# A change to a kernel

A Trainium2 kernel in Tile for eight cores. Each change is traced through the code before it is run; then its result is given, and at the end why.

## The inputs

From the reference program:

~~~python
kernel_name = 'mk_adaln_ffn_d2_seqx_r4_14c0d7'
~~~

The reference program's inputs, by name, type and shape, before any split over the cores:

~~~text
x: bfloat16 [8, 256, 256]
cond_8: bfloat16 [8, 8]
L0_cond_W_base: bfloat16 [256, 256]
L0_cond_b_base: bfloat16 [256]
L0_cond_As: bfloat16 [8, 16, 256]
L0_cond_Bs: bfloat16 [8, 256, 16]
L0_ffn_ln_g: bfloat16 [256]
L0_ffn_ln_b: bfloat16 [256]
L0_ffn_aw1: bfloat16 [256, 1024]
L0_ffn_ab1: bfloat16 [1024]
L0_ffn_aw2: bfloat16 [1024, 256]
L0_ffn_ab2: bfloat16 [256]
L0_ffn_gate_w: bfloat16 [256, 6]
L0_ffn_gate_b: bfloat16 [6]
L0_ffn_ew1: bfloat16 [6, 256, 512]
L0_ffn_eb1: bfloat16 [6, 512]
L0_ffn_ew2: bfloat16 [6, 512, 256]
L0_ffn_eb2: bfloat16 [6, 256]
L0_ffn_gens: bfloat16 [4, 256, 256]
L0_ffn_gc_w: bfloat16 [512, 1]
L0_ffn_gc_b: bfloat16 [1]
L1_cond_weight: bfloat16 [8, 256, 256]
L1_cond_mask: bfloat16 [256, 256]
L1_cond_bias: bfloat16 [256]
L1_ffn_router_w: bfloat16 [256, 14]
L1_ffn_rms_w: bfloat16 [14, 256]
L1_ffn_w1: bfloat16 [14, 256, 512]
L1_ffn_w2: bfloat16 [14, 512, 256]
L1_ffn_rms_w_s: bfloat16 [2, 256]
L1_ffn_w1_s: bfloat16 [2, 256, 512]
L1_ffn_w2_s: bfloat16 [2, 512, 256]
~~~

## The kernel

This version passes the check below. Parts that the changes do not touch are left out, as marked.

~~~python
import concourse.bass as bass
import concourse.tile as tile
from concourse import mybir
from concourse.masks import make_identity
from concourse.kernels.custom_comms.mesh import tile_mesh_allgather_device
F32 = mybir.dt.float32
BF = mybir.dt.bfloat16
AF = mybir.ActivationFunctionType
OP = mybir.AluOpType
GROUPS = [list(range(8))]
SQUARINGS = 5
def input_shard_spec():
    return {
        "x": (("core_a", "core_b", "hbm"), None, None),
        "cond_8": (("core_a", "core_b", "hbm"), None),
        "L0_ffn_gens": (("core_a", "core_b"), None, None),
    }
def kernel(tc, ins, outs):
    nc = tc.nc
    out = outs[0]
    ins = {k: v[:] for k, v in ins.items()}
    from contextlib import ExitStack
    with ExitStack() as ctx:
        cst = ctx.enter_context(tc.sbuf_pool(name="cst", bufs=1))
        wrk = ctx.enter_context(tc.sbuf_pool(name="wrk", bufs=2))
        psH = ctx.enter_context(tc.psum_pool(name="psH", bufs=5))
        psO = ctx.enter_context(tc.psum_pool(name="psO", bufs=3))
        psM = psO
        def ct(shape, dt, name):
            return cst.tile(shape, dt, name=name, tag=name)
        ident = ct([128, 128], BF, "ident")
# ... lines 32 to 37 stand in the diff
        g_sb = ct([128, 2, 256], BF, "g_sb")
        nc.sync.dma_start(out=g_sb[:], in_=ins["L0_ffn_gens"][0].rearrange("(c p) f -> p c f", p=128))
        x_sb = ct([128, 2, 256], BF, "x_sb")
        nc.scalar.dma_start(out=x_sb[:], in_=ins["x"][0].rearrange("(c p) f -> p c f", p=128))
        wb_sb = ct([128, 2, 256], BF, "wb_sb")
        nc.sync.dma_start(out=wb_sb[:], in_=ins["L0_cond_W_base"].rearrange("(c p) f -> p c f", p=128))
        as_sb = ct([128, 256], BF, "as_sb")
        nc.scalar.dma_start(out=as_sb[:], in_=ins["L0_cond_As"].rearrange("e r c -> (e r) c"))
        nc.scalar.activation(warm[:], warm[:], AF.Gelu)
        rowsA = ct([128, 128], BF, "rowsA")
        nc.vector.memset(rowsA[:], 0.0)
        rowb = ct([128, 1280], BF, "rowb")
        nc.vector.memset(rowb[:], 0.0)
        rowsB = ct([128, 128], BF, "rowsB")
        nc.vector.memset(rowsB[:], 0.0)
        eb2p = ct([128, 256], BF, "eb2p")
        nc.vector.memset(eb2p[:], 0.0)
        sel0 = ct([128, 128], BF, "sel0")
        nc.vector.memset(sel0[:], 0.0)
        nc.vector.memset(sel0[0:1, :], 1.0)
        bs_sb = ct([128, 2, 8, 16], BF, "bs_sb")
        nc.sync.dma_start(out=bs_sb[:, 0], in_=ins["L0_cond_Bs"][:, 0:128, :].rearrange("e o r -> o e r"))
        nc.scalar.dma_start(out=bs_sb[:, 1], in_=ins["L0_cond_Bs"][:, 128:256, :].rearrange("e o r -> o e r"))
        nc.sync.dma_start(out=rowb[0:1, 0:256], in_=ins["L0_cond_b_base"].unsqueeze(0))
        nc.sync.dma_start(out=rowsA[0:2, :], in_=r2(ins["L0_ffn_ln_g"]))
        nc.sync.dma_start(out=rowsA[2:4, :], in_=r2(ins["L0_ffn_ln_b"]))
        nc.sync.dma_start(out=rowsA[4:12, :], in_=r2(ins["L0_ffn_ab1"]))
        nc.sync.dma_start(out=rowsA[12:14, :], in_=r2(ins["L0_cond_b_base"]))
        gw = ct([128, 2, 6], BF, "gw")
        nc.gpsimd.dma_start(out=gw[:], in_=ins["L0_ffn_gate_w"].rearrange("(c p) e -> p c e", p=128))
        nc.gpsimd.dma_start(out=rowb[0:1, 1024:1030], in_=ins["L0_ffn_gate_b"].unsqueeze(0))
        nc.gpsimd.dma_start(out=rowsB[0:24, :], in_=ins["L0_ffn_eb1"].rearrange("e (c p) -> (e c) p", p=128))
        nc.gpsimd.dma_start(out=eb2p[0:6, :], in_=ins["L0_ffn_eb2"])
        nc.gpsimd.dma_start(out=rowb[0:1, 768:1024], in_=ins["L0_ffn_ab2"].unsqueeze(0))
        cb = ct([128, 8], BF, "cb")
        nc.gpsimd.dma_start(out=cb[:], in_=ins["cond_8"][0].partition_broadcast(128))
        aw1 = ct([128, 2, 1024], BF, "aw1")
        aw2 = ct([128, 8, 256], BF, "aw2")
        ew1 = [ct([128, 2, 512], BF, f"ew1_{e}") for e in range(6)]
        ew2 = [ct([128, 4, 256], BF, f"ew2_{e}") for e in range(6)]
        lw = ct([128, 8, 2, 256], BF, "lw")
        msk = ct([128, 2, 256], BF, "msk")
        w1 = [ct([128, 2, 512], BF, f"w1_{e}") for e in range(16)]
        w2 = [ct([128, 4, 256], BF, f"w2_{e}") for e in range(16)]
        big = []
        for c in range(2):
            big.append((aw1[:, c], ins["L0_ffn_aw1"][c * 128:(c + 1) * 128, :]))
        for c in range(2):
            big.append((aw2[:, 4 * c:4 * c + 4], ins["L0_ffn_aw2"][c * 512:(c + 1) * 512].rearrange("(c p) d -> p c d", p=128)))
        for e in range(6):
            big.append((ew1[e][:], ins["L0_ffn_ew1"][e].rearrange("(c p) h -> p c h", p=128)))
            big.append((ew2[e][:], ins["L0_ffn_ew2"][e].rearrange("(c p) d -> p c d", p=128)))
# ... lines 90 to 92 left out
        for e in range(16):
            s1 = ins["L1_ffn_w1_s"][e] if e < 2 else ins["L1_ffn_w1"][e - 2]
            s2 = ins["L1_ffn_w2_s"][e] if e < 2 else ins["L1_ffn_w2"][e - 2]
            big.append((w1[e][:], s1.rearrange("(c p) h -> p c h", p=128)))
            big.append((w2[e][:], s2.rearrange("(c p) d -> p c d", p=128)))
        DEPTH = 4
        hist = []
        for dst, src in big:
            i_ = nc.sync.dma_start(out=dst, in_=src)
            if len(hist) >= DEPTH:
                tc.add_manual_dep(i_.ins, hist[-DEPTH].ins.name, mybir.DependencyInfo(mybir.DependencyClass.Sync, mybir.DependencyReason.DATA), reason="pace")
            hist.append(i_)
        nc.gpsimd.dma_start(out=rowsB[24:52, :], in_=ins["L1_ffn_rms_w"].rearrange("e (c p) -> (e c) p", p=128))
        nc.gpsimd.dma_start(out=rowsB[52:56, :], in_=ins["L1_ffn_rms_w_s"].rearrange("e (c p) -> (e c) p", p=128))
        rowg = ct([128, 512], BF, "rowg")
        nc.vector.memset(rowg[:], 0.0)
        nc.gpsimd.dma_start(out=rowg[0:1, :], in_=ins["L0_ffn_gc_w"].rearrange("p o -> o p"))
        nc.gpsimd.dma_start(out=rowb[0:1, 256:512], in_=ins["L1_cond_bias"].unsqueeze(0))
        gcb = ct([128, 1], BF, "gcb")
        nc.gpsimd.dma_start(out=gcb[:], in_=ins["L0_ffn_gc_b"].partition_broadcast(128))
        rw = ct([128, 2, 14], BF, "rw")
        nc.gpsimd.dma_start(out=rw[:], in_=ins["L1_ffn_router_w"].rearrange("(c p) e -> p c e", p=128))
        def mm(o, l, r, s, e):
            nc.tensor.matmul(o, lhsT=l, rhs=r, start=s, stop=e)
        def tps(dst, src):
            nc.tensor.transpose(dst, src, ident[:])
        def copy_v(dst, src):
            nc.vector.tensor_copy(dst, src)
        def copy_s(dst, src):
            nc.scalar.copy(dst, src)
        def transpose256(src, name):
            ps = psM.tile([128, 2, 256], BF, name=name, tag="o")
            for c in range(2):
                for m in range(2):
                    tps(ps[:, c, m * 128:(m + 1) * 128], src[:, m, c * 128:(c + 1) * 128])
            return ps
        sc = 2.0 ** -SQUARINGS
        def ew(name, tag=None, bufs=1):
            return cst.tile([128, 2, 2, 256], BF, name=name, tag=tag or name, bufs=bufs)
        def sst(o, a, s, b):
# ... lines 133 to 185 stand in the diff
            nc.vector.tensor_copy(selL[:], E[:].rearrange("p k i (c f) -> p k (i c) f", f=128)[:, :, bass.ds((1 - vtr) * 2 + vch, 1), :].rearrange("p k a f -> p k (a f)"))
# ... lines 187 to 228 stand in the diff
            ts = slice(t * 128, (t + 1) * 128)
            py = psO.tile([128, 256], F32, name=f"py{t}", tag="o")
            for c in range(2):
# ... lines 232 to 237 stand in the diff
            nc.vector.bn_aggr(mv[:], bst[:])
# ... lines 239 to 248 stand in the diff
                tps(pz[:, c, :], z[:, c * 128:(c + 1) * 128])
# ... lines 250 to 255 stand in the diff
            nc.vector.tensor_copy(dst[..., 0:n], src_f32)
            nc.vector.tensor_tensor(out=dst[..., n:2 * n], in0=src_f32, in1=dst[..., 0:n], op=OP.subtract)
        def router_consts():
            ggf = ct([128, 2, 6], F32, "ggf")
            for c in range(2):
# ... lines 261 to 266 stand in the diff
            uf = ct([128, 6], F32, "uf")
            copy_v(uf[:], ps[:, 0:6])
            nc.vector.tensor_tensor(out=uf[:], in0=uf[:], in1=ps[:, 6:12], op=OP.add)
# ... lines 270 to 275 stand in the diff
                for c in range(2):
                    mm(ps[:, k, :], wb_sb[:, c, k * 128:(k + 1) * 128], gg[:, c, :], c == 0, False)
                mm(ps[:, k, :], as_sb[:, k * 128:(k + 1) * 128], uu[:], False, True)
# ... lines 279 to 289 stand in the diff
                    mm(ps[:, j, :], bb[:, c, j, :], gg[:, c, :], c == 0, c == 1)
            for c in range(2):
                mm(ps[:, 2, 0:6], bb[:, c, 2, :], gw[:, c, :], c == 0, False)
# ... lines 293 to 298 stand in the diff
            mv, rstd = S["mv"], S["rstd"]
            pl = psM.tile([128, 12], F32, name=f"pl{t}", tag="o")
            for c in range(2):
                mm(pl[:], xT[:, c, ts], vv[:, c, :], c == 0, c == 1)
            lg = ct([128, 8], F32, f"lg{t}")
            nc.vector.memset(lg[:, 6:8], -1e30)
            tmp = wrk.tile([128, 6], F32, name="ltmp", tag="ltmp")
            nc.vector.tensor_tensor(out=tmp[:], in0=pl[:, 0:6], in1=kk[:, 0, :], op=OP.add)
            nc.vector.tensor_tensor(out=tmp[:], in0=tmp[:], in1=pl[:, 6:12], op=OP.add)
            tm2 = wrk.tile([128, 6], F32, name="ltm2", tag="ltm2")
            nc.vector.tensor_scalar(out=tm2[:], in0=kk[:, 1, :], scalar1=mv[:, 0:1], scalar2=None, op0=OP.mult)
            nc.vector.tensor_tensor(out=tmp[:], in0=tmp[:], in1=tm2[:], op=OP.subtract)
            nc.vector.scalar_tensor_tensor(out=lg[:, 0:6], in0=tmp[:], scalar=rstd[:], in1=kk[:, 2, :], op0=OP.mult, op1=OP.add)
            m8 = wrk.tile([128, 8], F32, name="m8", tag="m8")
            nc.vector.max(m8[:], lg[:])
            d = wrk.tile([128, 1], F32, name="d", tag="d")
# ... lines 315 to 320 stand in the diff
            nc.vector.tensor_scalar(out=ge2[:], in0=lg[:, 0:6], scalar1=m8[:, 1:2], scalar2=w2_[:], op0=OP.is_ge, op1=OP.mult)
            ge1 = wrk.tile([128, 6], F32, name="ge1", tag="ge1")
            nc.vector.tensor_scalar(out=ge1[:], in0=lg[:, 0:6], scalar1=m8[:, 0:1], scalar2=th[:], op0=OP.is_ge, op1=OP.mult)
            wf = ct([128, 6], F32, f"wf{t}")
            nc.vector.tensor_tensor(out=wf[:], in0=ge1[:], in1=ge2[:], op=OP.add)
# ... lines 326 to 380 stand in the diff
            copy_v(cpb[:], ps[:, 0:56])
        cbf = ct([128, 8], F32, "cbf")
        gcbh = ct([128, 1], F32, "gcbh")
        gcB = ct([128, 2, 256], BF, "gcB")
        def gate_consts():
            nc.vector.tensor_scalar(out=gcbh[:], in0=gcb[:], scalar1=0.5, scalar2=None, op0=OP.mult)
            ps = psM.tile([128, 2, 256], F32, name="ps_gc", tag="o")
            mm(ps[:].rearrange("p a b -> p (a b)"), sel0[:], rowg[:], True, True)
            copy_s(gcB[:], ps[:])
        rr = ct([128, 2, 257], BF, "rr")
        def rotation():
            def pr(L, R, name):
                p_ = psH.tile([128, 2, 256], F32, name=name, tag="h")
                for m in range(2):
                    for k in range(2):
                        mm(p_[:, m, :], L(k)[:, m * 128:(m + 1) * 128], R(k), k == 0 and m == 0, k == 1 and m == 1)
                return p_
            r01T = ct([128, 2, 256], BF, "r01T")
            r23 = ct([128, 2, 256], BF, "r23")
            a_ = pr(lambda k: eall[:, 2 + k, :], lambda k: eall[:, k, :], "ps_r01")
# ... lines 401 to 406 stand in the diff
            junk = ct([128, 256], F32, "rgj")
# ... lines 408 to 413 stand in the diff
            junk = wrk.tile([128, 256], F32, name="laj", tag="laj")
            nc.vector.tensor_tensor_reduce(out=junk[:], in0=S["ab"][:], in1=gcB[:, 0, :], scale=0.5, scalar=gcbh[:], op0=OP.mult, op1=OP.add, accum_out=la[:])
            S["la"] = la
        def l0_tail(t):
            S = st[t]
            nb = S["nb"]
            pn = psM.tile([128, 2, 128], BF, name=f"pnT{t}", tag="o")
            for c in range(2):
# ... lines 422 to 427 stand in the diff
            th = wrk.tile([128, 1], F32, name="gth", tag="gth")
# ... lines 429 to 456 stand in the diff
            xh = st[t]["xh"]
            nc.vector.tensor_scalar(out=xs[:, 0, :], in0=xh[:, 0, :], scalar1=cpb[:, k:k + 1], scalar2=None, op0=OP.mult)
            nc.gpsimd.tensor_scalar(out=xs[:, 1, :], in0=xh[:, 1, :], scalar1=cpb[:, k + 1:k + 2], scalar2=None, op0=OP.mult)
            return xs
        def l1_head(t):
            S = st[t]
            py = psM.tile([128, 256], F32, name=f"py1{t}", tag="o")
            for c in range(2):
                mm(py[:], S["x1T"][:, c, :], wbt[:, c, :], c == 0, False)
            mm(py[:], sel0[:], rowb[:, 256:512], False, True)
# ... lines 467 to 477 stand in the diff
            xh = ct([128, 2, 128], BF, f"xh{t}")
# ... lines 479 to 484 stand in the diff
            pl = psM.tile([128, 14], F32, name=f"pl1{t}", tag="o")
            for c in range(2):
                mm(pl[:], xh[:, c, :], rw[:, c, :], c == 0, c == 1)
            sd = wrk.tile([128, 1], F32, name="sd", tag="sd")
            nc.vector.tensor_tensor(out=sd[:], in0=ms[:], in1=rs[:], op=OP.mult)
            lg = ct([128, 16], F32, f"lg1{t}")
            nc.vector.tensor_scalar(out=lg[:, 0:14], in0=pl[:], scalar1=sd[:], scalar2=None, op0=OP.mult)
# ... lines 492 to 501 stand in the diff
            num = wrk.tile([128, 15], F32, name="num", tag="num")
            nc.vector.tensor_scalar(out=num[:], in0=u[:], scalar1=-1.0, scalar2=1.0, op0=OP.mult, op1=OP.add)
            ex = wrk.tile([128, 15], F32, name="ex", tag="ex")
            nc.vector.tensor_tensor(out=ex[:], in0=num[:], in1=den[:], op=OP.mult)
            zs = wrk.tile([128, 1], F32, name="zs", tag="zs")
            nc.vector.reduce_sum(zs[:], ex[:, 0:14], axis=mybir.AxisListType.X)
            s1_ = wrk.tile([128, 1], F32, name="s1_", tag="s1_")
            nc.vector.scalar_tensor_tensor(out=s1_[:], in0=zs[:], scalar=1e-9, in1=ex[:, 14:15], op0=OP.mult, op1=OP.add)
            nc.vector.tensor_scalar(out=s1_[:], in0=s1_[:], scalar1=1.0, scalar2=None, op0=OP.add)
            nc.vector.reciprocal(s1_[:], s1_[:])
            mk = wrk.tile([128, 14], F32, name="mk", tag="mk")
            nc.vector.tensor_scalar(out=mk[:], in0=lg[:, 0:14], scalar1=m8[:, 1:2], scalar2=s1_[:], op0=OP.is_ge, op1=OP.mult)
# ... lines 514 to 567 stand in the diff
~~~

## The check

Each version is built for the chip and then run in the instruction-level simulator with its race detector on. The run must end, and the outputs must be finite and agree with the reference within bounds. A version can fail by a data race, a semaphore race, a deadlock, NaN or inf, wrong values, a read of memory that it has not written, or a refusal by the build. The simulator fills memory that was never written with NaN and refuses most reads of bytes that still belong to an earlier tile. Tile gives a tile its slot at its first write; tiles of one tag take their slots in the order in which the code first writes them, while other ready work may be reordered; a deadlock over slots is found when the kernel is built.

## Change 1, to the kernel above

~~~diff
--- before.py
+++ after.py
@@ -32,6 +32,9 @@
         make_identity(nc, ident[:])
         warm = ct([128, 1], F32, "warm")
         nc.vector.memset(warm[:], 0.0)
+        vp = nc.vector.partition_id()
+        vch = vp % 2
+        vtr = (vp // 2 + 1) % 2
         wer = ct([128, 1], BF, "wer")
         nc.gpsimd.dma_start(out=wer[:], in_=ins["cond_8"][0].unsqueeze(1).to_broadcast([8, 16]).unsqueeze(2))
         r2 = lambda ap: ap.rearrange("(c p) -> c p", p=128)
@@ -133,53 +136,56 @@
             nc.vector.scalar_tensor_tensor(out=o, in0=a, scalar=s, in1=b, op0=OP.mult, op1=OP.add)
         A = ew("A")
         A4 = ew("A4")
-        ident2 = ct([128, 128], BF, "ident2")
         iblk = ct([128, 2, 256], BF, "iblk")
         def expm_start():
             nc.vector.tensor_scalar(out=A[:, :, 0], in0=g_sb[:], scalar1=sc, scalar2=None, op0=OP.mult)
             ps = transpose256(g_sb, "ps_gT")
             nc.vector.tensor_scalar(out=A[:, :, 1], in0=ps[:], scalar1=sc, scalar2=None, op0=OP.mult)
-            nc.vector.tensor_scalar(out=A4[:], in0=A[:], scalar1=4.0, scalar2=None, op0=OP.mult)
-            nc.vector.tensor_scalar(out=ident2[:], in0=ident[:], scalar1=2.0, scalar2=None, op0=OP.mult)
+            nc.vector.tensor_scalar(out=A4[:, :, 0, :], in0=A[:, :, 0, :], scalar1=4.0, scalar2=None, op0=OP.mult)
             nc.gpsimd.memset(iblk[:], 0.0)
             for m in range(2):
                 nc.gpsimd.tensor_copy(iblk[:, m, m * 128:(m + 1) * 128], ident[:])
-        def prod2(X, Ys, name, add1=None):
-            p_ = [[psH.tile([128, 256], F32, name=f"{name}{i}{m}", tag="h") for m in range(2)] for i in range(2)]
-            for k in range(2):
-                for m in range(2):
-                    for i in range(2):
-                        if i == 1 and add1 is not None and k == m:
-                            mm(p_[i][m][:], add1[0], add1[1][:, m, i, :], k == 0, False)
-                        for n, Y in enumerate(Ys):
-                            first = k == 0 and n == 0 and not (i == 1 and add1 is not None and m == 0)
-                            mm(p_[i][m][:], X[:, k, 1 - i, m * 128:(m + 1) * 128], Y[:, k, i, :],
-                               first, k == 1 and n == len(Ys) - 1)
+        def prod(X, Ys, name):
+            p_ = [psH.tile([128, 256], F32, name=f"{name}{m}", tag="h") for m in range(2)]
+            for m in range(2):
+                for k in range(2):
+                    for n, Y in enumerate(Ys):
+                        mm(p_[m][:], X[:, k, 1, m * 128:(m + 1) * 128], Y[:, k, 0, :],
+                           k == 0 and n == 0, k == 1 and n == len(Ys) - 1)
             return p_
+        def twin(X, name):
+            pt = psM.tile([128, 2, 256], BF, name=name, tag="o")
+            for m in range(2):
+                for c in range(2):
+                    tps(pt[:, c, m * 128:(m + 1) * 128], X[:, m, 0, c * 128:(c + 1) * 128])
+            for c in range(2):
+                nc.scalar.copy(X[:, c, 1, :], pt[:, c, :])
         def expm():
-            p_ = prod2(A, [A], "ps_a2")
+            p_ = prod(A, [A], "ps_a2")
             a2 = ew("a2")
             for m in range(2):
-                nc.vector.tensor_copy(a2[:, m, 0, :], p_[0][m][:])
-                nc.scalar.copy(a2[:, m, 1, :], p_[1][m][:])
-            W = cst.tile([128, 2, 2, 256], F32, name="W", tag="W")
-            p_ = prod2(a2, [A4, a2], "ps_y")
-            for i in range(2):
-                sst(W[:, i], a2[:, i], 0.5, A[:, i])
+                nc.vector.tensor_copy(a2[:, m, 0, :], p_[m][:])
+            yield
+            twin(a2, "ps_a2T")
+            W = cst.tile([128, 2, 256], F32, name="W", tag="W")
+            sst(W[:], a2[:, :, 0], 0.5, A[:, :, 0])
+            yield
+            p_ = prod(a2, [A4, a2], "ps_y")
             E = ew("E0", "xe", 2)
             for m in range(2):
-                for i in range(2):
-                    sst(E[:, m, i, :], p_[i][m][:], 1.0 / 24, W[:, m, i, :])
+                sst(E[:, m, 0, :], p_[m][:], 1.0 / 24, W[:, m, :])
+            yield
+            twin(E, "ps_ET")
+            yield
             for s in range(SQUARINGS - 1):
-                p_ = prod2(E, [E], f"ps_s{s}", add1=(ident2[:], E))
+                p_ = prod(E, [E], f"ps_s{s}")
                 nE = ew(f"E{s + 1}", "xe", 2)
                 for m in range(2):
-                    sst(nE[:, m, 0, :], E[:, m, 0, :], 2.0, p_[0][m][:])
-                    nc.scalar.copy(nE[:, m, 1, :], p_[1][m][:])
+                    sst(nE[:, m, 0, :], E[:, m, 0, :], 2.0, p_[m][:])
+                yield
+                twin(nE, f"ps_E{s}T")
                 E = nE
-            vp = nc.vector.partition_id()
-            vch = vp % 2
-            vtr = (vp // 2 + 1) % 2
+                yield
             selL = ct([128, 2, 128], BF, "selL")
             selR = ct([128, 2, 256], BF, "selR")
             q_ = ct([128, 256], F32, "q_")
@@ -187,42 +193,44 @@
             nc.vector.tensor_copy(selR[:], E[:, :, bass.ds(vtr, 1), :].rearrange("p k a f -> p k (a f)"))
             sst(q_[:], E[:].rearrange("p k i f -> p (k i) f")[:, bass.ds(vch * 2 + vtr, 1), :].rearrange("p a f -> p (a f)"), 2.0,
                 iblk[:, bass.ds(vch, 1), :].rearrange("p a f -> p (a f)"))
+            yield
             pl_ = psH.tile([128, 256], F32, name="ps_last", tag="h")
             for k in range(2):
                 mm(pl_[:], selL[:, k, :], selR[:, k, :], k == 0, k == 1)
             emine = ct([128, 256], BF, "emine")
             nc.vector.tensor_tensor(out=emine[:], in0=pl_[:], in1=q_[:], op=OP.add)
             tile_mesh_allgather_device(tc, eall[:], emine[:], "R p f -> S p R f", replica_groups=GROUPS)
+            yield
         eall = ct([128, 8, 256], BF, "eall")
-        expm_start()
         xT = ct([128, 2, 256], BF, "xT")
-        copy_s(xT[:], transpose256(x_sb, "ps_xT")[:])
         wbT = ct([128, 2, 256], BF, "wbT")
-        copy_s(wbT[:], transpose256(wb_sb, "ps_wbT")[:])
         asT = ct([128, 2, 128], BF, "asT")
         bsT = ct([128, 256], BF, "bsT")
-        ps = psM.tile([128, 2, 128], BF, name="ps_as", tag="o")
-        for c in range(2):
-            tps(ps[:, c, :], as_sb[:, c * 128:(c + 1) * 128])
-        copy_s(asT[:], ps[:])
-        ps = psM.tile([128, 2, 128], BF, name="ps_bs", tag="o")
-        for c in range(2):
-            tps(ps[:, c, :], bs_sb[:, c].rearrange("p e r -> p (e r)"))
-        copy_s(bsT[:], ps[:].rearrange("p a b -> p (a b)"))
         wer2 = ct([128, 1], F32, "wer2")
-        nc.scalar.mul(wer2[:], wer[:], 2.0)
         hT = ct([128, 256], BF, "hT")
-        ps = psM.tile([128, 256], F32, name="ps_h", tag="o")
-        for c in range(2):
-            mm(ps[:], asT[:, c, :], xT[:, c, :], c == 0, c == 1)
-        nc.scalar.mul(hT[:], ps[:], wer2[:])
         cpk = ct([128, 16], F32, "cpk")
-        ps = psM.tile([128, 128], BF, name="ps_rowsA", tag="o")
-        tps(ps[:], rowsA[:])
-        copy_v(cpk[:], ps[:, 0:16])
         cpb = ct([128, 56], F32, "cpb")
         nhalf = ct([128, 1], F32, "nhalf")
         nc.vector.memset(nhalf[:], -0.5)
+        def cond_ab():
+            ps = psM.tile([128, 2, 128], BF, name="ps_as", tag="o")
+            for c in range(2):
+                tps(ps[:, c, :], as_sb[:, c * 128:(c + 1) * 128])
+            copy_s(asT[:], ps[:])
+            ps = psM.tile([128, 2, 128], BF, name="ps_bs", tag="o")
+            for c in range(2):
+                tps(ps[:, c, :], bs_sb[:, c].rearrange("p e r -> p (e r)"))
+            nc.scalar.mul(wer2[:], wer[:], 2.0)
+            copy_s(bsT[:], ps[:].rearrange("p a b -> p (a b)"))
+        def cond_h():
+            ps = psM.tile([128, 256], F32, name="ps_h", tag="o")
+            for c in range(2):
+                mm(ps[:], asT[:, c, :], xT[:, c, :], c == 0, c == 1)
+            nc.scalar.mul(hT[:], ps[:], wer2[:])
+        def small_a():
+            ps = psM.tile([128, 128], BF, name="ps_rowsA", tag="o")
+            tps(ps[:], rowsA[:])
+            copy_v(cpk[:], ps[:, 0:16])
         st = [dict(), dict()]
         def l0_head(t):
             S = st[t]
@@ -232,6 +240,7 @@
                 mm(py[:], xT[:, c, ts], wbT[:, c, :], c == 0, False)
             mm(py[:], hT[:, ts], bsT[:], False, False)
             mm(py[:], sel0[:], rowb[:, 0:256], False, True)
+            yield
             bst = wrk.tile([128, 6], F32, name="bst", tag="bst")
             nc.vector.bn_stats(bst[:], py[:])
             mv = ct([128, 2], F32, f"mv{t}")
@@ -239,10 +248,12 @@
             rstd = ct([128, 1], F32, f"rstd{t}")
             nc.vector.tensor_scalar(out=rstd[:], in0=mv[:, 1:2], scalar1=1e-5, scalar2=None, op0=OP.add)
             nc.gpsimd.tensor_tensor(out=rstd[:], in0=rstd[:], in1=nhalf[:], op=OP.pow)
+            yield
             z = wrk.tile([128, 256], BF, name="z", tag="z")
             nc.vector.tensor_scalar(out=z[:], in0=py[:], scalar1=mv[:, 0:1], scalar2=rstd[:], op0=OP.subtract, op1=OP.mult)
             res = ct([128, 256], F32, f"res{t}")
             nc.vector.tensor_tensor(out=res[:], in0=py[:], in1=x_sb[:, t, :], op=OP.add)
+            yield
             pz = psM.tile([128, 2, 128], BF, name=f"pz{t}", tag="o")
             xn = ct([128, 2, 128], BF, f"xn{t}")
             for c in range(2):
@@ -250,6 +261,7 @@
             for c in range(2):
                 nc.vector.tensor_scalar(out=xn[:, c, :], in0=pz[:, c, :], scalar1=cpk[:, c:c + 1], scalar2=cpk[:, 2 + c:3 + c], op0=OP.mult, op1=OP.add)
             S["xn"], S["res"], S["mv"], S["rstd"] = xn, res, mv, rstd
+            yield
         vv = ct([128, 2, 12], BF, "vv")
         kk = ct([128, 3, 6], F32, "kk")
         def hilo(dst, src_f32, n):
@@ -261,6 +273,12 @@
                 nc.vector.tensor_scalar(out=ggf[:, c, :], in0=gw[:, c, :], scalar1=cpk[:, c:c + 1], scalar2=None, op0=OP.mult)
             gg = ct([128, 2, 12], BF, "gg")
             hilo(gg, ggf[:], 6)
+            bb = ct([128, 2, 3, 128], BF, "bb")
+            for c in range(2):
+                nc.gpsimd.tensor_copy(bb[:, c, 0, :], cpk[:, 12 + c:13 + c].to_broadcast([128, 128]))
+                nc.gpsimd.memset(bb[:, c, 1, :], 1.0)
+                nc.gpsimd.tensor_copy(bb[:, c, 2, :], cpk[:, 2 + c:3 + c].to_broadcast([128, 128]))
+            yield
             ps = psM.tile([128, 12], F32, name="ps_u", tag="o")
             for c in range(2):
                 mm(ps[:], bs_sb[:, c].rearrange("p e r -> p (e r)"), gg[:, c, :], c == 0, c == 1)
@@ -270,6 +288,7 @@
             nc.vector.tensor_scalar(out=uf[:], in0=uf[:], scalar1=wer2[:], scalar2=None, op0=OP.mult)
             uu = ct([128, 12], BF, "uu")
             hilo(uu, uf[:], 6)
+            yield
             vf = ct([128, 2, 6], F32, "vf")
             ps = psM.tile([128, 2, 12], F32, name="ps_v", tag="o")
             for k in range(2):
@@ -279,11 +298,7 @@
             copy_v(vf[:], ps[:, :, 0:6])
             nc.vector.tensor_tensor(out=vf[:], in0=vf[:], in1=ps[:, :, 6:12], op=OP.add)
             hilo(vv, vf[:], 6)
-            bb = ct([128, 2, 3, 128], BF, "bb")
-            for c in range(2):
-                nc.gpsimd.tensor_copy(bb[:, c, 0, :], cpk[:, 12 + c:13 + c].to_broadcast([128, 128]))
-                nc.gpsimd.memset(bb[:, c, 1, :], 1.0)
-                nc.gpsimd.tensor_copy(bb[:, c, 2, :], cpk[:, 2 + c:3 + c].to_broadcast([128, 128]))
+            yield
             ps = psM.tile([128, 3, 12], F32, name="ps_k", tag="o")
             for j in range(2):
                 for c in range(2):
@@ -293,6 +308,7 @@
             mm(ps[:, 2, 0:6], sel0[:], rowb[:, 1024:1030], False, True)
             copy_v(kk[:], ps[:, :, 0:6])
             nc.vector.tensor_tensor(out=kk[:, 0:2, :], in0=kk[:, 0:2, :], in1=ps[:, 0:2, 6:12], op=OP.add)
+            yield
         def l0_router(t):
             S = st[t]
             ts = slice(t * 128, (t + 1) * 128)
@@ -315,6 +331,7 @@
             nc.vector.tensor_tensor(out=d[:], in0=m8[:, 0:1], in1=m8[:, 1:2], op=OP.subtract)
             th = wrk.tile([128, 1], F32, name="th", tag="th")
             nc.scalar.activation(th[:], d[:], AF.Tanh, scale=0.5)
+            yield
             w2_ = wrk.tile([128, 1], F32, name="w2_", tag="w2_")
             nc.vector.tensor_scalar(out=w2_[:], in0=th[:], scalar1=-0.5, scalar2=0.5, op0=OP.mult, op1=OP.add)
             ge2 = wrk.tile([128, 6], F32, name="ge2", tag="ge2")
@@ -326,55 +343,69 @@
             wp = ct([128, 128], BF, f"wp{t}")
             nc.gpsimd.memset(wp[:], 0.0)
             copy_v(wp[:, 0:6], wf[:])
+            yield
             pwT = psM.tile([128, 128], BF, name=f"pwT{t}", tag="o")
             tps(pwT[:], wp[:])
             wT = ct([128, 128], BF, f"wT{t}")
             copy_v(wT[:], pwT[:])
             S["wf"], S["wT"] = wf, wT
+            yield
         def gelu_chunks(hh, p_, cols, j0, n):
             for j in range(n):
                 nc.scalar.activation(hh[:, j0 + j, :], p_[:, j, :], AF.Gelu, bias=cols[:, j:j + 1])
-        def l0_abel(t):
+        def l0_ffn(t):
             S = st[t]
             xn = S["xn"]
             ah = wrk.tile([128, 8, 128], BF, name="ah", tag="ah")
-            for q in range(2):
-                p_ = psH.tile([128, 4, 128], F32, name=f"pah{t}{q}", tag="h")
-                for j in range(4):
-                    hc = q * 4 + j
-                    for c in range(2):
-                        mm(p_[:, j, :], aw1[:, c, hc * 128:(hc + 1) * 128], xn[:, c, :], c == 0, c == 1)
-                gelu_chunks(ah, p_, cpk[:, 4 + q * 4:8 + q * 4], q * 4, 4)
-            pa = psO.tile([128, 256], F32, name=f"pa{t}", tag="o")
-            for hc in range(8):
-                mm(pa[:], ah[:, hc, :], aw2[:, hc, :], hc == 0, False)
-            mm(pa[:], sel0[:], rowb[:, 768:1024], False, True)
-            ab = ct([128, 256], F32, f"ab{t}")
-            copy_v(ab[:], pa[:])
-            ra = ct([128, 256], F32, f"ra{t}")
-            nc.vector.tensor_tensor(out=ra[:], in0=pa[:], in1=S["res"][:], op=OP.add)
-            S["ab"], S["ra"] = ab, ra
-        def l0_moe(t):
-            S = st[t]
-            xn = S["xn"]
             acc = ct([128, 256], F32, f"macc{t}")
             nb = ct([128, 256], BF, f"nb{t}")
-            pw = psO.tile([128, 256], F32, name=f"pm{t}", tag="o")
-            mm(pw[:], S["wT"][:], eb2p[:], True, True)
-            copy_v(acc[:], pw[:])
-            for e in range(6):
-                p_ = psH.tile([128, 4, 128], F32, name=f"peh{t}{e}", tag="h")
+            S["nb"] = nb
+            hid = {}
+            def first(u):
+                p_ = psH.tile([128, 4, 128], F32, name=f"ph{t}{u}", tag="h")
                 for j in range(4):
                     for c in range(2):
-                        mm(p_[:, j, :], ew1[e][:, c, j * 128:(j + 1) * 128], xn[:, c, :], c == 0, c == 1)
-                hh = wrk.tile([128, 4, 128], BF, name="hh", tag="hh", bufs=3)
-                gelu_chunks(hh, p_, cpb[:, e * 4:e * 4 + 4], 0, 4)
+                        w = aw1[:, c, (u * 4 + j) * 128:(u * 4 + j + 1) * 128] if u < 2 else ew1[u - 2][:, c, j * 128:(j + 1) * 128]
+                        mm(p_[:, j, :], w, xn[:, c, :], c == 0, c == 1)
+                if u < 2:
+                    gelu_chunks(ah, p_, cpk[:, 4 + u * 4:8 + u * 4], u * 4, 4)
+                else:
+                    hid[u] = wrk.tile([128, 4, 128], BF, name="hh", tag="hh", bufs=4)
+                    gelu_chunks(hid[u], p_, cpb[:, (u - 2) * 4:(u - 2) * 4 + 4], 0, 4)
+            def second(u):
+                if u == 0:
+                    S["pa"] = psO.tile([128, 256], F32, name=f"pa{t}", tag="o")
+                if u < 2:
+                    pa = S["pa"]
+                    for j in range(4):
+                        mm(pa[:], ah[:, u * 4 + j, :], aw2[:, u * 4 + j, :], u == 0 and j == 0, False)
+                    if u == 1:
+                        mm(pa[:], sel0[:], rowb[:, 768:1024], False, True)
+                        ab = ct([128, 256], F32, f"ab{t}")
+                        copy_v(ab[:], pa[:])
+                        ra = ct([128, 256], F32, f"ra{t}")
+                        nc.vector.tensor_tensor(out=ra[:], in0=pa[:], in1=S["res"][:], op=OP.add)
+                        S["ab"], S["ra"] = ab, ra
+                        pw = psO.tile([128, 256], F32, name=f"pm{t}", tag="o")
+                        mm(pw[:], S["wT"][:], eb2p[:], True, True)
+                        copy_v(acc[:], pw[:])
+                    return
+                e = u - 2
                 po = psO.tile([128, 256], F32, name=f"pmo{t}{e}", tag="o")
                 for j in range(4):
-                    mm(po[:], hh[:, j, :], ew2[e][:, j, :], j == 0, j == 3)
+                    mm(po[:], hid[u][:, j, :], ew2[e][:, j, :], j == 0, j == 3)
                 dst = nb if e == 5 else acc
                 nc.vector.scalar_tensor_tensor(out=dst[:], in0=po[:], scalar=S["wf"][:, e:e + 1], in1=acc[:], op0=OP.mult, op1=OP.add)
-            S["nb"] = nb
+            first(0)
+            yield
+            first(1)
+            yield
+            for u in range(8):
+                if u + 2 < 8:
+                    first(u + 2)
+                    yield
+                second(u)
+                yield
         def small_b():
             ps = psM.tile([128, 128], BF, name="ps_rowsB", tag="o")
             tps(ps[:], rowsB[:])
@@ -401,6 +432,7 @@
             b_ = pr(lambda k: eall[:, 4 + k, :], lambda k: eall[:, 6 + k, :], "ps_r23")
             copy_s(r01T[:], a_[:])
             copy_v(r23[:], b_[:])
+            yield
             c_ = pr(lambda k: r01T[:, k, :], lambda k: r23[:, k, :], "ps_r")
             copy_v(rr[:, :, 0:256], c_[:])
             rg = ct([128, 2], F32, "rg")
@@ -408,6 +440,7 @@
             for k in range(2):
                 nc.vector.tensor_tensor_reduce(out=junk[:], in0=c_[:, k, :], in1=gcB[:, 1, :], scale=1.0, scalar=0.0, op0=OP.mult, op1=OP.add, accum_out=rg[:, k:k + 1])
             copy_v(rr[:, :, 256:257], rg[:].unsqueeze(2))
+            yield
         def gate_pre(t):
             S = st[t]
             la = ct([128, 1], F32, f"la{t}")
@@ -422,6 +455,7 @@
                 tps(pn[:, c, :], nb[:, c * 128:(c + 1) * 128])
             nT = ct([128, 2, 128], BF, f"nT{t}")
             copy_v(nT[:], pn[:])
+            yield
             pd = psM.tile([128, 257], F32, name=f"pd{t}", tag="o")
             for c in range(2):
                 mm(pd[:], nT[:, c, :], rr[:, c, :], c == 0, c == 1)
@@ -429,28 +463,34 @@
             nc.scalar.activation(th[:], pd[:, 256:257], AF.Tanh, bias=S["la"][:], scale=0.5)
             df = wrk.tile([128, 256], F32, name="df", tag="df")
             nc.vector.tensor_tensor(out=df[:], in0=pd[:, 0:256], in1=S["ab"][:], op=OP.subtract)
+            yield
             g = wrk.tile([128, 1], F32, name="gg_", tag="gg_")
             nc.vector.tensor_scalar(out=g[:], in0=th[:], scalar1=0.5, scalar2=0.5, op0=OP.mult, op1=OP.add)
             x1b = wrk.tile([128, 256], BF, name="x1b", tag="x1b")
             nc.vector.scalar_tensor_tensor(out=x1b[:], in0=df[:], scalar=g[:], in1=S["ra"][:], op0=OP.mult, op1=OP.add)
             x1 = ct([128, 256], F32, f"x1{t}")
             nc.vector.scalar_tensor_tensor(out=x1[:], in0=df[:], scalar=g[:], in1=S["ra"][:], op0=OP.mult, op1=OP.add)
+            yield
             px = psM.tile([128, 2, 128], BF, name=f"pxT{t}", tag="o")
             for c in range(2):
                 tps(px[:, c, :], x1b[:, c * 128:(c + 1) * 128])
             x1T = ct([128, 2, 128], BF, f"x1T{t}")
             copy_v(x1T[:], px[:])
             S["x1"], S["x1T"] = x1, x1T
+            yield
         wbt = ct([128, 2, 256], BF, "wbt")
         def l1_weights():
             copy_v(cbf[:], cb[:])
             acc = ct([128, 2, 256], F32, "wacc")
             nc.vector.tensor_scalar(out=acc[:], in0=lw[:, 0], scalar1=cbf[:, 0:1], scalar2=None, op0=OP.mult)
             for g in range(1, 8):
+                yield
                 nc.vector.scalar_tensor_tensor(out=acc[:], in0=lw[:, g], scalar=cbf[:, g:g + 1], in1=acc[:], op0=OP.mult, op1=OP.add)
             wbo = ct([128, 2, 256], BF, "wbo")
             nc.vector.tensor_tensor(out=wbo[:], in0=acc[:], in1=msk[:], op=OP.mult)
+            yield
             copy_v(wbt[:], transpose256(wbo, "ps_wbt")[:])
+            yield
         def scaled(t, e):
             k = 52 + e * 2 if e < 2 else 24 + (e - 2) * 2
             xs = wrk.tile([128, 2, 128], BF, name="xs", tag="xs", bufs=4)
@@ -467,11 +507,15 @@
             junk = wrk.tile([128, 256], BF, name="junk", tag="junk")
             ms = ct([128, 1], F32, f"ms{t}")
             nc.scalar.activation(junk[:], py[:], AF.Square, accum_out=ms[:])
+            yield
             nc.vector.tensor_scalar(out=ms[:], in0=ms[:], scalar1=1.0 / 256, scalar2=1.1920929e-07, op0=OP.mult, op1=OP.add)
             rs = ct([128, 1], F32, f"rs{t}")
             nc.gpsimd.tensor_tensor(out=rs[:], in0=ms[:], in1=nhalf[:], op=OP.pow)
+            yield
+            yield
             z = wrk.tile([128, 256], BF, name="z1", tag="z")
             nc.vector.tensor_scalar(out=z[:], in0=py[:], scalar1=rs[:], scalar2=None, op0=OP.mult)
+            yield
             pz = psM.tile([128, 2, 128], BF, name=f"pz1{t}", tag="o")
             for c in range(2):
                 tps(pz[:, c, :], z[:, c * 128:(c + 1) * 128])
@@ -479,6 +523,7 @@
             copy_v(xh[:], pz[:])
             S["xh"] = xh
             S["ms"], S["rs"] = ms, rs
+            yield
         def l1_router(t):
             S = st[t]
             xh, ms, rs = S["xh"], S["ms"], S["rs"]
@@ -492,10 +537,12 @@
             m8 = wrk.tile([128, 8], F32, name="m81", tag="m8")
             nc.vector.max(m8[:], lg[:, 0:14])
             copy_v(lg[:, 14:15], m8[:, 1:2])
+            yield
             dd = wrk.tile([128, 15], F32, name="dd", tag="dd")
             nc.vector.tensor_scalar(out=dd[:], in0=lg[:, 0:15], scalar1=m8[:, 0:1], scalar2=-0.5, op0=OP.subtract, op1=OP.mult)
             u = wrk.tile([128, 15], F32, name="u", tag="u")
             nc.scalar.activation(u[:], dd[:], AF.Tanh)
+            yield
             den = wrk.tile([128, 15], F32, name="den", tag="den")
             nc.vector.tensor_scalar(out=den[:], in0=u[:], scalar1=1.0, scalar2=None, op0=OP.add)
             nc.vector.reciprocal(den[:], den[:])
@@ -514,54 +561,97 @@
             wt = ct([128, 14], F32, f"wt{t}")
             nc.vector.tensor_tensor(out=wt[:], in0=mk[:], in1=ex[:, 0:14], op=OP.mult)
             S["wt"] = wt
+            yield
         def l1_ffn(t):
             S = st[t]
-            xh = S["xh"]
             acc = ct([128, 256], F32, f"acc{t}")
-            po = None
-            for e in range(16):
-                xs = scaled(t, e)
+            xs, hid = {}, {}
+            def first(e):
                 p_ = psH.tile([128, 4, 128], F32, name=f"p1h{t}{e}", tag="h")
                 for j in range(4):
                     for c in range(2):
-                        mm(p_[:, j, :], w1[e][:, c, j * 128:(j + 1) * 128], xs[:, c, :], c == 0, c == 1)
-                hh = wrk.tile([128, 4, 128], BF, name="h1", tag="hh", bufs=3)
-                nc.scalar.activation(hh[:], p_[:], AF.Silu)
+                        mm(p_[:, j, :], w1[e][:, c, j * 128:(j + 1) * 128], xs[e][:, c, :], c == 0, c == 1)
+                hid[e] = wrk.tile([128, 4, 128], BF, name="h1", tag="hh", bufs=4)
+                nc.scalar.activation(hid[e][:], p_[:], AF.Silu)
+            def second(e):
                 if e != 1:
-                    po = psO.tile([128, 256], F32, name=f"po{t}{e}", tag="o")
+                    S["po"] = psO.tile([128, 256], F32, name=f"po{t}{e}", tag="o")
+                po = S["po"]
                 for j in range(4):
-                    mm(po[:], hh[:, j, :], w2[e][:, j, :], e != 1 and j == 0, e >= 1 and j == 3)
+                    mm(po[:], hid[e][:, j, :], w2[e][:, j, :], e != 1 and j == 0, e >= 1 and j == 3)
                 if e == 1:
                     nc.vector.tensor_tensor(out=acc[:], in0=po[:], in1=S["x1"][:], op=OP.add)
                 elif e >= 2:
-                    dst = acc
-                    if e == 15:
-                        dst = ct([128, 256], BF, f"fin{t}")
-                    nc.vector.scalar_tensor_tensor(out=dst[:], in0=po[:], scalar=S["wt"][:, e - 2:e - 1], in1=acc[:], op0=OP.mult, op1=OP.add)
+                    S["fin"] = acc if e < 15 else ct([128, 256], BF, f"fin{t}")
+                    nc.vector.scalar_tensor_tensor(out=S["fin"][:], in0=po[:], scalar=S["wt"][:, e - 2:e - 1], in1=acc[:], op0=OP.mult, op1=OP.add)
+            for e in range(3):
+                xs[e] = scaled(t, e)
+            first(0)
+            yield
+            first(1)
+            yield
+            for e in range(16):
+                if e + 3 < 16:
+                    xs[e + 3] = scaled(t, e + 3)
+                if e + 2 < 16:
+                    first(e + 2)
+                    yield
+                second(e)
+                yield
             ev = ct([128, 8, 256], BF, f"ev{t}")
-            tile_mesh_allgather_device(tc, ev[:], dst[:], "R p f -> S p R f", replica_groups=GROUPS)
+            tile_mesh_allgather_device(tc, ev[:], S["fin"][:], "R p f -> S p R f", replica_groups=GROUPS)
             nc.sync.dma_start(out=out[:, t * 128:(t + 1) * 128, :].rearrange("r p f -> p r f"), in_=ev[:])
-        l0_head(0)
-        router_consts()
-        l0_router(0)
-        l0_head(1)
-        l0_router(1)
-        expm()
-        l0_abel(0)
-        small_b()
-        gate_consts()
-        gate_pre(0)
-        l0_moe(0)
-        rotation()
-        l1_weights()
-        l0_tail(0)
-        l1_head(0)
-        l0_abel(1)
-        gate_pre(1)
-        l0_moe(1)
-        l1_router(0)
-        l0_tail(1)
-        l1_head(1)
-        l1_ffn(0)
-        l1_router(1)
-        l1_ffn(1)
+            yield
+        def seq(*gens):
+            for g in gens:
+                if isinstance(g, int):
+                    for _ in range(g):
+                        yield
+                else:
+                    yield from g
+        def call(f, *a):
+            f(*a)
+            yield
+        def lazy(f, *a):
+            yield from f(*a)
+        def step(*gens):
+            for g in gens:
+                next(g, None)
+        def run(main, *sides):
+            for _ in main:
+                step(*sides)
+        def drain(*gens):
+            for g in gens:
+                for _ in g:
+                    pass
+        def rowsT():
+            small_a()
+            yield
+        with tc.manual_schedule(engines={mybir.EngineType.PE, mybir.EngineType.Activation, mybir.EngineType.DVE, mybir.EngineType.Pool}):
+            expm_start()
+            copy_s(xT[:], transpose256(x_sb, "ps_xT")[:])
+            copy_s(wbT[:], transpose256(wb_sb, "ps_wbT")[:])
+            X = expm()
+            H0, H1 = l0_head(0), l0_head(1)
+            cond_ab()
+            step(X)
+            cond_h()
+            step(X)
+            step(H0)
+            small_a()
+            step(H0, X, H1, H0, H1, X, H0, X, H1, H0, X, H1)
+            RC = seq(lazy(router_consts), lazy(l0_router, 0), lazy(l0_router, 1))
+            step(RC, X, RC, H1, X)
+            small_b()
+            side = seq(call(gate_consts), 6, call(gate_pre, 0))
+            LW = seq(9, l1_weights())
+            run(l0_ffn(0), X, RC, side, LW)
+            drain(X, RC, side)
+            T0 = seq(1, rotation(), l0_tail(0), l1_head(0))
+            side = seq(6, call(gate_pre, 1))
+            run(l0_ffn(1), T0, LW, side)
+            drain(T0, LW, side)
+            T1 = seq(l1_router(0), l0_tail(1), l1_head(1), l1_router(1))
+            run(l1_ffn(0), T1)
+            drain(T1)
+            run(l1_ffn(1))
~~~

### Trace

1. Hunks in order.
   - `vp`, `vch`, `vtr` move to the top.
   - `ident2` goes. `A4` fills only half 0. `prod2` becomes `prod` (two "h" banks, plain half only) plus `twin` (one "o" bank, four transposes, two ScalarE copies). `W` shrinks to [128,2,256]. `expm` becomes a generator.
   - The setup blocks become `cond_ab`, `cond_h` and `small_a`.
   - `l0_head`, `router_consts` (with `bb` moved earlier), the routers, `rotation`, `l0_tail`, `l1_weights` and `l1_head` get yields.
   - `l0_abel` and `l0_moe` merge into `l0_ffn`. `l1_ffn` gets look-ahead. "hh" goes from 3 to 4 buffers.
   - The call list becomes interleaved generators under `tc.manual_schedule` for PE, Activation, DVE and Pool.

2. Algebra of `prod`. lhsT is `X[:, k, 1, m*128:...]`, the transposed half, so lhsT.T @ `Y[:, k, 0, :]` summed over k gives rows m of X·Y. `ps_y` is a2(4A+a2) = 4A³+A⁴, and /24 gives A³/6+A⁴/24. `W` is A²/2+A. The sum is exp(A)−1. Each squaring step forms 2E+E². This is the removed computation for half 0. Half 0 of `A4` is all that is read, since `Y[:, k, 0, :]` is its only use.

3. Is half 1 written before each read? `A[:, :, 1]` comes from `ps_gT`. `twin(a2, ...)` precedes `ps_y`, `twin(E, "ps_ET")` precedes s=0, and `twin(nE, ...)` precedes the next `prod`. After s=3, `twin` runs before `selL` and `selR`, which pick halves by `vtr`. `twin` puts `X[:, m, 0, c*128:...]` into `pt[:, c, m*128:...]`, which is the transpose. Its runs are 128 bf16 elements on 4-byte boundaries, the case in which the Trainium skill's PSUM page says every transposed element lands at its own address. No half is read unwritten.

4. Accumulation flags. The same page says a first matmul clears the whole bank's bits on the 32-partition quadrants it writes. In `prod` each `p_[m]` has a bank of its own and starts only at k=0, n=0. In `first`, the four j groups share a bank, but each finishes both c before the next starts. `pa` starts only at u=0, j=0 and continues at u=1. `po` starts at e=0 and closes at e=1, j=3. Matmuls interleaved between these steps write other tiles, hence other banks.

5. Do the "o" slots (3) deadlock under fixed order? By hand: step(H0) opens `py0`, and `small_a` opens and reads its tile at once. In `step(H0, X, H1, H0, H1, X, H0, X, H1, H0, X, H1)`, H0 does bn, X does `ps_y`, H1 opens `py1` (two live), and H0 reads `py0` for the last time in `res`. Then X's twin opens: `py1` plus one. H0's `pz` is also `py1` plus one. H1's third step closes `py1`. The peak is two. In `l0_ffn`, `pa` lives from trip 4 to trip 6, and side tiles open and close within one step; `pm` opens after the last read of `pa` is issued. In `l1_head`, `py` spans four steps, beside one `pmo`/`po`. In `l1_ffn`, `po` spans e=0 and 1 while T1 is at `pn` or `pd`, each read in its step. Three slots are never exceeded.

6. "h" slots (5): `prod`, `ps_last`, `ph`, `p1h` and the rotation tiles are all read within the step that writes them. `rotation` has `a_` and `b_` live together, then `c_`. Each slot's release depends only on instructions earlier in program order.

7. "hh" and "xs". `first(u+2)` comes before `second(u)`, so three "hh" tiles live among four. For "xs", 0, 1, 2 are made, then at e=0 tile 3; at e=1 tile 4 takes slot 0, whose reader `first(0)` is already issued. In the last trips, e=13 to 15, no new "xs" or "hh" is made.

8. Is `S["wT"]` ready for `second(1)` of `l0_ffn(0)`? Trips: `first(0)` 1, `first(1)` 2, `first(2)` 3, `second(0)` 4, `first(3)` 5, `second(1)` 6. RC had two steps before the run. Side steps 1 and 2 give `vv` and `kk`, 3 to 5 give the router's three yields, and `S["wT"]` is set at step 5. Trip 6 reads it: in time by one trip. `S["wf"]` is set there too.

9. `gate_pre(0)`: `gate_consts` is step 1, six idle are 2 to 7, so it runs at step 8; `S["ab"]` appeared at trip 6. `gate_pre(1)` runs at step 7, again after trip 6. `cpb` is filled by `small_b` before the run.

10. `expm` has 14 yields: 4, 8, then 2. Two came first, four in the long step and two in the next; six remain, so the gather is issued at main step 6 of 16 and `eall` is written before `rotation` reads it. `E` in tag "xe" has two buffers; E2 takes E0's slot after E1's update has read E0.

11. `wbt`: LW idles nine, steps 10 to 16 cover g=1..7; in the second run step 1 makes `wbo` and step 2 `wbt`. T0 reaches `l1_head(0)` at step 8 (idle 1, rotation 2, tail 4). Ordered.

12. `S["wt"]`: `l1_router(0)` finishes at step 3 of T1; `second(2)` is trip 8. `S["x1"]` and `S["xh"]` of t=0 are set by `drain(T0, LW, side)`. For t=1, `drain(T1)` sets them before `l1_ffn(1)`. `S["fin"]` at e=15 is the bf16 tile that is gathered.

13. Moved operands. Pool's `bb` copies read `cpk`, in SBUF, written by `small_a` before RC starts. No Pool instruction touches PSUM. `wer2` is written in `cond_ab`, before `cond_h` and RC use it. `hT` precedes H0, and `cpk` precedes H0's `pz` step. The bodies that look up `S[...]` eagerly, `l0_ffn`, `l0_router` and `gate_pre` among them, start lazily, through `lazy`, `call` or the first `next`. SBUF: "hh" grows by 1 KiB, `W` shrinks by 2 KiB, and `ident2` frees 256 B.

14. Weighing. Dataflow dependences are still tracked by Tile, and manual order follows a program order that is realizable with the slots. The riskiest new access is `second(1)` reading `S["wT"]`, closed by the fifth side step that runs `S["wf"], S["wT"] = wf, wT`. What remains is how `manual_schedule` treats the gather's own instructions, which the Trainium skill does not say. The forecast is that the version should pass.

Verdict before the run: it passes the check (chance of passing: 85 in 100).

### Result

The version passed the check.

## Why change 1 passed

A near version read memory that it had not written, or went out of bounds:

~~~text
concourse.bass_interp.WorkerFailure: Worker process crashed during simulation: 1 (exit code 1), 2 (exit code 1), 3 (exit code 1), 4 (exit code 1), 5 (exit code 1), 6 (exit code 1), 7 (exit code 1), 8 (exit code 1)
Worker 1 raised RuntimeError: Attempt to read data for sbuf tensor wbt_284 (id: 91) accessed memory that's uninitialized
(The other workers' errors are in this exception's `raised`, and on stderr.)
~~~

From that version to this one:

~~~diff
--- before.py
+++ after.py
@@ -645,7 +645,7 @@
             small_b()
             side = seq(call(gate_consts), 6, call(gate_pre, 0))
-            run(l0_ffn(0), X, RC, side)
+            LW = seq(9, l1_weights())
+            run(l0_ffn(0), X, RC, side, LW)
             drain(X, RC, side)
-            LW = lazy(l1_weights)
             T0 = seq(1, rotation(), l0_tail(0), l1_head(0))
             side = seq(6, call(gate_pre, 1))
~~~

The deciding read is in `l1_head(0)`: `mm(py[:], S["x1T"][:, c, :], wbt[:, c, :], c == 0, False)`. Tile takes a read's dependences from the accesses that the code has issued before it, so where the generators are stepped decides whether this matmul waits for the write of `wbt`.

`T0` idles one step, takes two in `rotation` and four in `l0_tail`, and reaches that matmul at step 8 of `run(l0_ffn(1), T0, LW, side)`.

In the near version `LW = lazy(l1_weights)` starts in that same run. Its step 1 makes the first `acc` term, steps 2 to 8 add g=1 to 7 and form `wbo` (step 8), and step 9 writes `wbt`. The read at step 8 therefore comes first. The message names the tensor, `wbt_284`, as uninitialized, which fits.

Here `LW = seq(9, l1_weights())` also rides in `run(l0_ffn(0), X, RC, side, LW)`, which has 16 steps. Nine are idle, step 10 makes the first term, and steps 11 to 16 add g=1 to 6. In the second run step 1 adds g=7 and forms `wbo`, and step 2 writes `wbt`, six steps before the read.

The rule is the simulator's refusal to read unwritten memory, from the message, applied to the generator order in the code.

On a chip. No chip run of this version is shown, and a pass in the simulator leaves that open.

The trace in hindsight. Step 11 decided it: `wbt` at step 2 of the second run against a read at step 8.

Step 11 is false in one count: "steps 10 to 16 cover g=1..7". Step 10 stops at the first yield inside the loop, so steps 11 to 16 cover g=1 to 6, and g=7 falls in the second run's step 1. Its write and read steps stand.

Step 7 is false in "e=13 to 15, no new "xs" or "hh" is made". At e=13, e+2 is 15, so `first(15)` still makes an "hh" tile; only "xs" has ended, at e=12.

Step 12 is loose in "`drain(T1)` sets them": T1 has 15 yields and `l1_ffn(0)` has 33, so T1 ends inside the run and the drain finds nothing left (T0, with 12 yields against 16, likewise). The order it concludes stands.

The pass settles, in the simulator, the doubt in step 14 about the gather under `manual_schedule`.

To carry over. When work is moved into generators stepped beside a main loop under a manual schedule, count the yields of the producer and the consumer from their start points and check that the write's step comes before the read's.
